# A change to a kernel

A Trainium2 kernel in raw Bass. Each change is traced through the code before it is run; then its result is given, and at the end why.

## The inputs

From the reference program:

~~~python
kernel_name = 'mk_prb_d2_jaxref_r4_60d1b3'
~~~

The reference program's inputs, by name, type and shape:

~~~text
L0_attn_x: float32 [2, 2048, 256]
L0_attn_W_z: float32 [256, 256]
L0_attn_W_params: float32 [96, 256]
L0_attn_conv_w: float32 [256, 1, 4]
L0_attn_W_dt: float32 [256, 64]
L0_attn_b_dt: float32 [256]
L0_attn_A_log: float32 [256, 16]
L0_attn_D: float32 [256]
L0_attn_W_out: float32 [256, 256]
L0_ffn_controller: float32 [256, 16, 4]
L0_ffn_f1: float32 [256, 16, 4, 64]
L0_ffn_f2: float32 [16, 4, 64, 256]
L0_ffn_bias: float32 [16, 4, 64]
L1_attn_fw_Win: float32 [256, 1024]
L1_attn_fw_convw: float32 [512, 4]
L1_attn_fw_convb: float32 [512]
L1_attn_fw_Wx: float32 [512, 48]
L1_attn_fw_Wdt: float32 [16, 512]
L1_attn_fw_bdt: float32 [512]
L1_attn_fw_Alog: float32 [512, 16]
L1_attn_fw_D: float32 [512]
L1_attn_fw_Wout: float32 [512, 256]
L1_attn_bw_Win: float32 [256, 1024]
L1_attn_bw_convw: float32 [512, 4]
L1_attn_bw_convb: float32 [512]
L1_attn_bw_Wx: float32 [512, 48]
L1_attn_bw_Wdt: float32 [16, 512]
L1_attn_bw_bdt: float32 [512]
L1_attn_bw_Alog: float32 [512, 16]
L1_attn_bw_D: float32 [512]
L1_attn_bw_Wout: float32 [512, 256]
L1_attn_fwn_w: float32 [256]
L1_attn_fwn_b: float32 [256]
L1_attn_fin_w: float32 [256]
L1_attn_fin_b: float32 [256]
L1_attn_ff_W1: float32 [256, 512]
L1_attn_ff_b1: float32 [512]
L1_attn_ff_W2: float32 [512, 256]
L1_attn_ff_b2: float32 [256]
L1_ffn_W_exp: float32 [256, 1024]
L1_ffn_b_exp: float32 [1024]
L1_ffn_up_weights: float32 [10, 512, 2, 2]
L1_ffn_up_bias: float32 [1024]
L1_ffn_down_weights: float32 [10, 512, 2, 2]
L1_ffn_W_con: float32 [1024, 256]
L1_ffn_b_con: float32 [256]
L1_ffn_down_bias: float32 [256]
~~~

## The kernel

This version passes the check below. Parts that the changes do not touch are left out, as marked.

~~~python
from contextlib import ExitStack
import concourse.bass as bass
from concourse import mybir
ALU = mybir.AluOpType
ACT = mybir.ActivationFunctionType
F32 = mybir.dt.float32
BF16 = mybir.dt.bfloat16
AX = mybir.AxisListType
P = 128
E = 256
C = E // P
B = 2
L = 2048
T = B * L
TT = 512
TC = 1024
NS = 16
KC = 4
PAD = KC - 1
LP = L + 2 * PAD
GROUPS = 4
UNITS = GROUPS * NS
CREDIT = 2
EPS = 1e-5
ds = bass.ds
class Mem:
# ... lines 27 to 29 left out
    def sb(self, name, shape, dt=F32):
        return self.ctx.enter_context(self.nc.sbuf_tensor(f"{self.tag}_{name}", shape, dt))
    def ps(self, name, shape, dt=F32):
        return self.ctx.enter_context(self.nc.psum_tensor(f"{self.tag}_{name}", shape, dt))
    def sem(self, name):
        Mem.used.append(self.nc.alloc_semaphore(name=f"{self.tag}_{name}"))
# ... lines 36 to 40 left out
def constants(nc, k):
    with ExitStack() as ctx:
# ... lines 43 to 46 left out
        def _(dve):
            dve.memset(k.mean[:], 1.0 / E)
            dve.memset(k.xn[:, :, :, 0:PAD], 0.0)
            dve.memset(k.xn[:, :, :, PAD + L:LP], 0.0).then_inc(zeroed, 1)
# ... lines 51 to 56 left out
def selectors(pool, k, built):
    pool.memset(k.sel[:], 0.0).then_inc(built, 1)
    for part in range(3):
        pool.wait_ge(built, 1 + part)
        pool.affine_select(out=k.sel[:], in_=k.sel[:], compare_op=ALU.not_equal, fill=1.0, base=-32 * part,
                           pattern=[[-1, NS], [0, P]], channel_multiplier=1).then_inc(built, 1)
def layernorm(nc, k, src, load=None, save=None, before=None):
    with ExitStack() as ctx:
# ... lines 65 to 73 left out
        logged, newton, normed, saved = m.sem("logged"), m.sem("newton"), m.sem("normed"), m.sem("saved")
# ... lines 75 to 78 left out
        def over_batches(engine, body):
            if before is None:
                with engine.Fori(0, B) as b:
                    body(b)
            else:
                for b in range(B):
# ... lines 85 to 96 left out
        def _(sp):
            if load is not None:
                def body(b):
                    for q in range(PB):
                        sp.wait_ge(centred, b * (q + 2) + 1)
                        sp.dma_start(src[:, :, ds(b * L + q * TT, TT)],
                                     load.rearrange("(c p) t -> p c t", p=P)[:, :, ds(b * L + q * TT, TT)]
# ... lines 104 to 111 left out
        def _(pool):
            pool.sem_inc(normed, 2)
            def body(b):
                for q in range(PB):
                    i = b * PB + q
                    if save is not None:
                        pool.wait_ge(before.added, 2 + (i + 1))
                        pool.dma_start(save.rearrange("(c p) t -> p c t", p=P)[:, :, ds(b * L + q * TT, TT)],
                                       src[:, :, ds(b * L + q * TT, TT)]).then_inc(saved, 16)
                    pool.wait_ge(newton, 4 + 2 * i + 2)
                    for c in range(C):
                        xs = k.xn[:, c, b, ds(PAD + q * TT, TT)]
                        ins = pool.tensor_tensor(xs, xs, rstd[:, q % 2, :], ALU.mult)
                    ins.then_inc(normed, 1)
            over_batches(pool, body)
            if save is not None:
                pool.wait_ge(saved, 16 * B * PB)
        @block.tensor
        def _(pe):
            if before is not None:
                pe.sem_inc(before.out_ready, 2)
# ... lines 133 to 135 left out
            def body(b):
                def means(q):
# ... lines 138 to 140 left out
                    if before is not None:
                        pe.wait_ge(before.added, 2 + (i + 1))
                    pe.wait_ge(centred, i + 1)
                    for c in range(C):
                        mm = pe.matmul(stat[:, q % 2, :], half_mean[:], src[:, c, ds(b * L + q * TT, TT)],
# ... lines 146 to 157 left out
        def _(act):
            act.preload_act_table_set("natural_log_exp_and_others")
# ... lines 160 to 162 left out
            def body(b):
                def squares(q):
# ... lines 165 to 167 left out
                    act.activation(sq[:, q % 2], k.xn[:, :, b, ds(PAD + q * TT, TT)], ACT.Square,
                                   scale=2.0).then_inc(squared, 1)
                def roots(q):
# ... lines 171 to 173 left out
                    act.activation(logv[:, q % 2, :], var[:, q % 2, :], ACT.Ln, bias=epst[:, 0:1]).then_inc(logged, 1)
# ... lines 175 to 181 left out
        def _(dve):
            dve.memset(epst[:], EPS)
            dve.memset(half_mean[:], 0.5 / E).then_inc(set_up, 1)
            if before is not None:
                dve.sem_inc(before.added, 2)
            dve.sem_inc(centred, 2)
            dve.sem_inc(newton, 4)
            def body(b):
                def centre(q):
                    i = b * PB + q
                    dve.wait_ge(mean_ready, i + 1)
                    for c in range(C):
                        ins = dve.scalar_tensor_tensor(
                            out=k.xn[:, c, b, ds(PAD + q * TT, TT)], in0=src[:, c, ds(b * L + q * TT, TT)], scalar=-0.5,
                            in1=stat[:, q % 2, :], op0=ALU.mult, op1=ALU.add)
                    ins.then_inc(centred, 1)
                def correct(q):
# ... lines 199 to 201 left out
                    dve.scalar_tensor_tensor(out=ra[:, j, :], in0=var[:, j, :], scalar=EPS, in1=r2[:, j, :], op0=ALU.add,
                                             op1=ALU.mult).then_inc(newton, 1)
                    dve.wait_ge(newton, 4 + 2 * i + 1)
                    dve.wait_ge(normed, 1 + i)
                    dve.scalar_tensor_tensor(out=rstd[:, j, :], in0=ra[:, j, :], scalar=-3.0, in1=r0[:, j, :],
                                             op0=ALU.add, op1=ALU.mult).then_inc(newton, 1)
                staggered(centre, correct, before and (lambda q: before.add(dve, b * PB + q, q % 2)))
            over_batches(dve, body)
def scan_counts(it, g):
    return it * UNITS + g * NS
class ScanRing:
    def __init__(self, m):
        banks = m.ps("banks", [P, 8, TT])
        self.banks = banks
# ... lines 216 to 218 left out
        self.drive = m.sb("drive", [P, 3, TC])
        self.h = m.sb("h", [P, 3, TC])
        self.prod = m.sb("prod", [P, 2, TC])
# ... lines 222 to 226 left out
        self.sum_done = m.sem("sum_done")
def flat(ap):
    return ap.rearrange("p a t -> p (a t)")
def dve_credits(dve, r):
    dve.sem_inc(r.scan_done, CREDIT)
def split_rows(dve, step, i, rows, parts, half, mid, rest):
    dve.tensor_copy(parts[0:32, :], rows).then_inc(step, 1)
    dve.wait_ge(step, i * 5 + 1)
    dve.tensor_tensor(rest, rows, parts[0:32, :], ALU.subtract).then_inc(step, 1)
# ... lines 236 to 239 left out
    dve.tensor_tensor(rest, rest, mid, ALU.subtract).then_inc(step, 1)
    dve.wait_ge(step, i * 5 + 4)
    dve.tensor_copy(parts[64:96, :], rest).then_inc(step, 1)
def mixer0(nc, k, acc):
    R = 64
    G = GROUPS
    a = k.a
    H2 = L // TC
# ... lines 248 to 254 left out
    ALL_POOL, ALL_DVE = by_pool(UNITS), by_dve(UNITS)
    c0_rows = nc.dram_tensor("c0_rows", (B * NS, L), F32, kind="Internal").ap()
    blocks = [(c, hf) for c in range(C) for hf in range(H2)]
    with ExitStack() as ctx:
        m = Mem(nc, ctx, "mix0")
        wz, wout = m.sb("wz", [P, C, E]), m.sb("wout", [P, C, E])
        wpar = m.sb("wpar", [P, C, P])
        wdt = m.sb("wdt", [P, E])
        taps, bdt, alog, dcol = m.sb("taps", [P, C, KC]), m.sb("bdt", [P, C]), m.sb("alog", [P, C, NS]), m.sb("dcol", [P, C])
        ea, neg_a, mask, keep = (m.sb(n, [P, C * NS]) for n in ("ea", "neg_a", "mask", "keep"))
# ... lines 265 to 272 stand in the diff
        rows, dtin = shared[0:32, :], shared[64:64 + R, :]
        c_row, diag = m.sb("c_row", [P, TC]), m.sb("diag", [P, 2, P])
        parts = m.sb("parts", [96, L], BF16)
        state = m.sb("state", [P, C * (NS + 1)])
        zs = m.sb("zs", [P, C, L])
        r = ScanRing(m)
        banks = r.banks
        flatb = banks[:].rearrange("p a t -> p (a t)")
        decay = [flat(banks[:, 0:2, :]), flat(banks[:, 2:4, :])]
        y_bank = banks[:, 6:8, :]
# ... lines 283 to 302 stand in the diff
        @block.sync
        def _(sp):
            sp.wait_ge(cleared, 1)
            for dst, src in (
# ... lines 307 to 311 left out
                (taps[:], a["conv_w"].rearrange("(c p) k -> p c k", p=P)),
                (bdt[:], a["b_dt"]),
                (alog[:], a["A_log"].rearrange("(c p) n -> p c n", p=P)),
                (dcol[:], a["D"]),
# ... lines 316 to 322 stand in the diff
                sp.sem_inc(rows_kept, 1)
                for i in range(UNITS):
                    if pooled(i):
                        hf = blocks[i // NS][1]
                        sp.wait_ge(pooled_ready, b * ALL_POOL + (1 + by_pool(i)))
                        sp.dma_start(c_row[:], c0_rows[ds(b * NS + i % NS, 1), hf * TC:(hf + 1) * TC].broadcast_to((P, TC))
                                     ).then_inc(row_loaded, 16)
        @block.gpsimd
# ... lines 331 to 344 stand in the diff
                    pool.wait_ge(mask_ready, b * UNITS + (i + 1))
                    pool.tensor_tensor(r.drive[:, i % 3, :], r.drive[:, i % 3, :], part(du, i // NS),
                                       ALU.add).then_inc(r.drive_ready, 1)
                def products(i):
                    pool.wait_ge(r.scan_done, CREDIT + b * UNITS + (i + 1))
                    pool.wait_ge(row_loaded, b * (16 * ALL_POOL) + 16 * (by_pool(i) + 1))
                    pool.wait_ge(r.sum_done, CREDIT + b * UNITS + (i - 1))
                    pool.tensor_tensor(r.prod[:, i % 2, :], r.h[:, i % 3, :], c_row[:], ALU.mult).then_inc(pooled_ready, 1)
                drives(0)
                for i in range(UNITS):
                    if i + 1 < UNITS:
# ... lines 356 to 359 left out
        def _(act):
            act.preload_act_table_set("natural_log_exp_and_others")
            act.wait_ge(loaded, LOADS)
            act.activation(ea[:], alog[:].rearrange("p c n -> p (c n)"), ACT.Exp).then_inc(ea_ready, 1)
# ... lines 364 to 373 stand in the diff
                act.wait_ge(rows_kept, b + 1)
                act.activation(dtin, flatb[64:128, 0:L], ACT.Copy).then_inc(par_kept, 1)
                act.activation(rows, flatb[0:32, 0:L], ACT.Copy).then_inc(par_kept, 1)
                for c in range(C):
# ... lines 378 to 404 stand in the diff
                    act.activation(r.drive[:, i % 3, :], part(dd, i // NS), ACT.Copy,
                                   scale=mask[:, at:at + 1]).then_inc(mask_ready, 1)
                def decays(i):
                    c = blocks[i // NS][0]
                    at = c * NS + i % NS
                    act.activation(decay[i % 2], part(dt, i // NS), ACT.Exp, scale=neg_a[:, at:at + 1]).then_inc(r.decay_ready, 1)
                def save_state(i):
# ... lines 412 to 415 left out
                    act.wait_ge(r.scan_done, CREDIT + b * UNITS + (i + 1))
                    act.activation(state[:, at:at + 1], r.h[:, i % 3, TC - 1:TC], ACT.Copy).then_inc(saved, 1)
                def diagonal(i):
                    at = blocks[i // NS][0] * NS + i % NS
# ... lines 420 to 427 stand in the diff
                        masked(i + 1)
                    if i:
                        save_state(i - 1)
                    if pooled(i):
                        diagonal(i)
        @block.vector
        def _(dve):
            dve.memset(wpar[:], 0.0).then_inc(cleared, 1)
            dve.memset(one[:], 1.0)
            dve.sem_inc(added, 3)
# ... lines 438 to 440 left out
            dve.tensor_scalar(neg_a[:], ea[:], -1.0, None, ALU.mult).then_inc(setup, 1)
            dve.tensor_scalar(mask[:], ea[:], 1e-5, None, ALU.is_lt).then_inc(setup, 1)
            dve.wait_ge(setup, 2)
            dve.tensor_scalar(keep[:], mask[:], -1.0, 1.0, ALU.mult, ALU.add).then_inc(setup, 1)
            dve.tensor_scalar(den[:], neg_a[:], 1e-10, None, ALU.add).then_inc(setup, 1)
            dve.wait_ge(setup, 4)
            dve.tensor_tensor(den[:], den[:], mask[:], ALU.subtract).then_inc(setup, 1)
            dve.wait_ge(setup, 5)
            dve.reciprocal(rec[:], den[:]).then_inc(setup, 1)
            dve.wait_ge(setup, 6)
            dve.tensor_tensor(rsum[:], rec[:], keep[:], ALU.mult).then_inc(setup, 1)
            dve.wait_ge(setup, 7)
# ... lines 453 to 459 stand in the diff
                        if t == 1:
                            dve.wait_ge(tap0, b * C + (c + 1))
                        else:
# ... lines 463 to 498 stand in the diff
                        dve.wait_ge(rs_ready, b * G + (g + 1))
# ... lines 500 to 514 stand in the diff
                    dve.wait_ge(r.decay_ready, b * UNITS + (i + 1))
                    dve.wait_ge(r.drive_ready, b * UNITS + (i + 1))
                    if i >= 3:
                        if pooled(i - 3):
                            dve.wait_ge(pooled_ready, b * ALL_POOL + (1 + by_pool(i - 2)))
                        else:
                            dve.wait_ge(r.prod_ready, b * ALL_DVE + by_dve(i - 2))
                        if not blocks[(i - 3) // NS][1]:
                            dve.wait_ge(saved, b * (C * NS) + (blocks[(i - 3) // NS][0] * NS + (i - 3) % NS + 1))
                    if hf:
                        dve.wait_ge(saved, b * (C * NS) + (c * NS + i % NS + 1))
                    dve.tensor_tensor_scan(r.h[:, i % 3, :], decay[i % 2], r.drive[:, i % 3, :], state[:, at:at + 1],
                                           ALU.mult, ALU.add).then_inc(r.scan_done, 1)
                def products(i):
                    at = blocks[i // NS][0] * NS + i % NS
                    dve.wait_ge(r.scan_done, CREDIT + b * UNITS + (i + 1))
                    dve.wait_ge(r.chat_ready, b * ALL_DVE + by_dve(i + 1))
                    dve.wait_ge(r.sum_done, CREDIT + b * UNITS + i - 1 if i else CREDIT + b * UNITS)
                    dve.scalar_tensor_tensor(out=r.prod[:, i % 2, :], in0=r.h[:, i % 3, :], scalar=reff[:, at:at + 1],
                                             in1=flat(r.chat), op0=ALU.mult, op1=ALU.mult).then_inc(r.prod_ready, 1)
                def gate_y(g):
                    yg = part(u, g, 1)
                    dve.wait_ge(r.sum_done, CREDIT + scan_counts(b, g) + NS)
                    dve.tensor_tensor(yg, flat(y_bank), yg, ALU.subtract).then_inc(y_step, 1)
                    dve.wait_ge(y_step, b * G + (g + 1))
                    dve.wait_ge(gate_ready, b * G + (g + 1))
                    dve.tensor_tensor(yg, yg, part(zs, g), ALU.mult).then_inc(gated, 1)
                scans(0)
                for i in range(UNITS):
                    if i + 1 < UNITS:
                        scans(i + 1)
                    if not pooled(i):
                        products(i)
# ... lines 548 to 558 stand in the diff
            pe.sem_inc(out_ready, 1)
            pe.wait_ge(loaded, LOADS)
            pe.wait_ge(setup, SETUP)
            for c in range(C):
# ... lines 563 to 578 stand in the diff
                    for q in range(2):
                        mm = pe.matmul(banks[:, dt_bank[g % 2] + q, :], wdt[64:64 + R, c * P:(c + 1) * P],
                                       dtin[:, hf * TC + q * TT:hf * TC + (q + 1) * TT], start=True, stop=True)
                    mm.then_inc(dt_ready, 1)
                def row_sums(g):
                    c, hf = blocks[g]
                    for q in range(2):
                        o = hf * TC + q * TT
# ... lines 587 to 598 stand in the diff
                    else:
                        pe.wait_ge(gate_ready, b * G + (g - 1))
                    for q in range(2):
                        for kk in range(C):
                            mm = pe.matmul(banks[:, z_bank[g] + q, :], wz[:, kk, c * P:(c + 1) * P],
# ... lines 604 to 609 stand in the diff
                def spread_c(i):
                    hf = blocks[i // NS][1]
                    for q in range(2):
                        o = hf * TC + q * TT
                        mm = pe.matmul(r.chat[:, q, :], k.sel[:, i % NS, :], parts[:, o:o + TT], start=True, stop=True)
                    mm.then_inc(r.chat_ready, 1)
                def add(i):
                    which = diag[:, by_pool(i) % 2, :] if pooled(i) else k.ident[:]
                    for q in range(2):
                        mm = pe.matmul(y_bank[:, q, :], which, r.prod[:, i % 2, q * TT:(q + 1) * TT],
                                       start=i % NS == 0, stop=True, skip_group_check=True)
                    mm.then_inc(r.sum_done, 1)
                spread_c(0)
                for i in range(UNITS):
# ... lines 624 to 626 left out
                    else:
                        pe.wait_ge(r.prod_ready, b * ALL_DVE + by_dve(i + 1))
                        after = i + 1 + pooled(i + 1)
                        if after < UNITS:
                            spread_c(after)
                    if i % NS == 0 and i:
                        pe.wait_ge(gated, b * G + i // NS)
                    add(i)
                pe.wait_ge(gated, b * G + 3)
                for n in range(G):
                    hf, c = n // C, n % C
                    if n == 2:
                        pe.wait_ge(gated, b * G + G)
                    for q in range(2):
                        o = 1 + hf * TC + q * TT
# ... lines 642 to 644 left out
                    mm.then_inc(out_ready, 1)
def experts0(nc, k, acc):
    GS, SL, F = 16, 64, 64
    NG = L // GS
    QG = TT // GS
    NQ = L // TT
# ... lines 651 to 654 left out
    z = nc.dram_tensor("slot_outputs", (B, NG, SL, E), F32, kind="Internal").ap()
    with ExitStack() as keep:
        perm_t = Mem(nc, keep, "exp").sb("perm_t", [P, T])
        with ExitStack() as ctx:
            m = Mem(nc, ctx, "exa")
            ctrl, bias = m.sb("ctrl", [P, C, P]), m.sb("bias", [P, SL // 2])
# ... lines 661 to 671 left out
            banks = m.ps("banks", [P, 8, TT])
# ... lines 673 to 681 left out
            def _(sp):
                ctl = a["controller"].rearrange("(c p) m -> p c m", p=P)
                for dst, src in ((ctrl[:, :, 0:SL], ctl), (ctrl[:, :, SL:P], ctl), (bias[:], a["bias"]),
# ... lines 685 to 688 left out
                for n in range(B * NE):
# ... lines 690 to 697 left out
            def _(pool):
                for n in range(B * NE):
# ... lines 700 to 705 left out
                for r in range(KEPT):
                    pool.wait_ge(stored[r], 16 * (2 * B * NE // KEPT))
# ... lines 708 to 712 left out
            def _(act):
# ... lines 714 to 716 left out
                def keep_tokens(i):
# ... lines 718 to 722 left out
                    act.activation(work[:, i % 2, :], flat(banks[:, 1:3, :]), ACT.Copy).then_inc(xtok_ready, 1)
                def keep_selected(i, hh):
# ... lines 725 to 727 left out
                    for v in (0, 1):
                        for c in range(C):
                            to, of = selected(i, hh, v, c)
                            ins = act.activation(to, of, ACT.Copy)
                    ins.then_inc(act_sel, 1)
# ... lines 733 to 740 left out
                for b in range(B):
# ... lines 742 to 749 left out
            def _(dve):
# ... lines 751 to 756 left out
                def choose(i):
                    lg = banks[:, 0, :].rearrange("p (g t) -> p g t", t=GS)
# ... lines 759 to 762 left out
                    dve.tensor_tensor(ltg, lg, tie[:], ALU.add).then_inc(pstep, 1)
# ... lines 764 to 772 left out
                    dve.tensor_tensor(pq[:].rearrange("p (g t) -> p g t", t=GS), ltg, parity[:],
                                      ALU.mult).then_inc(perm_ready, 1)
# ... lines 775 to 779 left out
                def keep_selected(i, hh):
# ... lines 781 to 783 left out
                    for v in (2, 3):
                        for c in range(C):
                            to, of = selected(i, hh, v, c)
                            ins = dve.tensor_copy(to, of)
                    ins.then_inc(dve_sel, 1)
                def relu(n):
# ... lines 790 to 794 left out
                    dve.tensor_tensor(inner[:, j], hidden[j].rearrange("p (s g) -> p s g", g=P),
                                      bias[:, at:at + EG // 2].unsqueeze(2).broadcast_to([P, EG // 2, P]),
# ... lines 797 to 821 left out
            def _(pe):
# ... lines 823 to 832 left out
                def turn(i):
# ... lines 834 to 911 left out
        layernorm(nc, k, acc, save=k.x1, before=Combine(acc, perm_t, z, k.ident[:]))
class Combine:
    def __init__(self, acc, perm_t, z, ident):
        self.acc, self.perm_t, self.z, self.ident = acc, perm_t, z, ident
    def place(self, m):
# ... lines 917 to 921 left out
        (self.tok_ready, self.tok_kept, self.out_ready, self.added) = (m.sem(n) for n in (
            "tok_ready tok_kept out_ready added").split())
    def load(self, sp, i, i2, j):
        zr = self.z.rearrange("b (q r h) s d -> (h s) (b q) r d", h=2, r=TT // 32)
        sp.wait_ge(self.tok_ready, 8 + i * 4 - 4)
        sp.dma_start(self.zp[:, j], zr[:, ds(i, 1)].rearrange("p q r d -> p (q r) d")).then_inc(self.z_loaded[j], 16)
    def products(self, pe, i, i2, j):
        pe.wait_ge(self.z_loaded[j], i2 * 16 + 16)
        def turned(q):
            pe.wait_ge(self.tok_kept, 2 + i * 4 + (q + 1))
            if q == 0:
                pe.wait_ge(self.added, i + 2)
# ... lines 934 to 944 left out
        turned(3).then_inc(self.out_ready, 1)
    def keep(self, act, i, j):
        for q in range(4):
            act.wait_ge(self.tok_ready, 8 + i * 4 + (q + 1))
            act.wait_ge(self.out_ready, 2 + i - 1)
            act.activation(self.tok[:, j, q, :], self.by_token[:, q % 2, 0:E], ACT.Copy).then_inc(self.tok_kept, 1)
    def add(self, dve, i, j):
        dve.wait_ge(self.out_ready, 2 + (i + 1))
        ac = self.acc[:, :, ds(i * TT, TT)]
        dve.tensor_tensor(ac, self.out[:], ac, ALU.add).then_inc(self.added, 1)
# ... lines 955 to 981 left out
def mixer1(nc, k):
# ... lines 983 to 987 left out
    SLOTS, HR = 4, 3
# ... lines 989 to 1014 left out
    with ExitStack() as ctx:
# ... lines 1016 to 1023 left out
        one, eps, zero = m.sb("one", [P, 1]), m.sb("eps", [P, 1]), m.sb("zero", [P, PAD])
# ... lines 1025 to 1032 left out
        side_in, prod = m.sb("side_in", [P, 3, TC]), m.sb("prod", [P, 2, TC])
        h = m.sb("h", [P, HR, TC])
        x = m.sb("x", [P, 2, PAD + TC])
        lin, ex = (m.sb(n, [P, TC])[:] for n in ("lin", "ex"))
# ... lines 1037 to 1040 left out
        banks = m.ps("banks", [P, 8, TT])
        drive = [flat(banks[:, 2:4, :]), flat(banks[:, 4:6, :])]
        y_bank = banks[:, 6:8, :]
        (loaded, cleared, ea_ready, setup, averaged, in_loaded, wdt_loaded, wz_loaded, wout_loaded, wout_ready,
# ... lines 1045 to 1047 left out
         exp_done, one_more, log_done, soft_step, soft_done, dtu_ready) = (m.sem(n) for n in (
# ... lines 1049 to 1067 left out
        def _(sp):
# ... lines 1069 to 1095 left out
            def load_yf(p, hf):
                if not way(p):
                    return
                if p + 1 < NP and hf == 0:
                    sp.wait_ge(soft_done, (p + 2) * MB)
# ... lines 1101 to 1160 left out
        def _(pool):
            def times_u(p, g, hf):
                pool.wait_ge(soft_done, p * MB + g + 1)
                pool.wait_ge(u_ready, p * MB + g + 1)
                ins = pool.tensor_tensor(half(dtu[:, g, :], hf), half(dt[:, g, :], hf), half(u[:, p % 2, g, :], hf), ALU.mult)
                if hf:
                    ins.then_inc(dtu_ready, 1)
            def product(un):
# ... lines 1169 to 1171 left out
                if un >= 2:
                    pool.wait_ge(sum_done, un - 1)
                pool.tensor_tensor(prod[:, un % 2, :], spread[:, i % SLOTS, :], h[:, un % HR, :],
                                   ALU.mult).then_inc(prod_ready, 1)
            def drives(un, hf):
# ... lines 1177 to 1182 left out
                ins = pool.tensor_tensor(half(side_in[:, 2, :], hf), half(spread[:, i % SLOTS, :], hf),
                                         half(dtu[:, g % MB, :], hf), ALU.mult)
                if hf:
                    ins.then_inc(pooled_ready, 1)
# ... lines 1187 to 1203 left out
        def _(act):
# ... lines 1205 to 1211 left out
            def decays(un):
# ... lines 1213 to 1215 left out
                if at % NS == 0:
                    act.wait_ge(soft_done, p * MB + at // NS + 1)
# ... lines 1218 to 1245 left out
            def skip(p, g):
                if p or g:
                    act.wait_ge(gated, p * MB + g)
                else:
                    act.wait_ge(y_opened, 1)
                act.activation(flat(y_bank), u[:, p % 2, g, :], ACT.Copy, scale=small[:, way(p), 2, g:g + 1]).then_inc(skip_done, 1)
            def silu_u(p, g):
                act.wait_ge(tap_done, p * 12 + 3 * (g + 1))
                act.activation(u[:, p % 2, g, :], u[:, p % 2, g, :], ACT.Silu).then_inc(u_ready, 1)
            def silu_z(p, g):
                act.wait_ge(skip_done, p * MB + g + 1)
                for hf in range(2):
                    key = ("z", p, g, hf)
                    act.wait_ge(full[steps.bank(*key)], steps.full(*key))
                    act.activation(half(u[:, p % 2, g, :], hf), side_bank(*key), ACT.Silu).then_inc(free[steps.bank(*key)], 1)
# ... lines 1261 to 1281 left out
            def soft_in(p, g):
                i = p * MB + g
                if i:
                    act.wait_ge(soft_done, i)
                if g == 0 and p >= WAY + 2:
                    act.wait_ge(y_out, 2 * (p - 1))
                bias = small[:, way(p), 1, g:g + 1]
                for hf in range(2):
# ... lines 1290 to 1292 left out
                    act.activation(half(ex, hf), side_bank(*key), ACT.Abs, bias=bias).then_inc(free[steps.bank(*key)], 1)
            def soft_exp(p, g):
# ... lines 1295 to 1297 left out
                act.activation(ex, ex, ACT.Exp, scale=-1.0).then_inc(exp_done, 1)
            def soft_log(p, g):
                i = p * MB + g
                act.wait_ge(exp_done, i + 1)
# ... lines 1302 to 1304 left out
                act.activation(dt[:, g, :], ex, ACT.Identity, bias=one[:]).then_inc(one_more, 1)
# ... lines 1306 to 1308 left out
                act.activation(dtu[:, g, :], ex, ACT.Ln, bias=one[:]).then_inc(log_done, 1)
# ... lines 1310 to 1317 left out
            def roots(p, hf):
# ... lines 1319 to 1324 left out
                act.activation(logv[:], side_bank(*key), ACT.Ln, bias=eps[:]).then_inc(logged, 1)
# ... lines 1326 to 1394 left out
        def _(dve):
            def centre_wout(count):
                dve.tensor_reduce(wsum[:], wout[:], axis=AX.X, op=ALU.add).then_inc(averaged, 1)
                dve.wait_ge(averaged, 2 * count + 1)
                dve.tensor_scalar(wsum[:], wsum[:], -1.0 / E, None, ALU.mult).then_inc(averaged, 1)
                dve.wait_ge(averaged, 2 * count + 2)
                for g in range(MB):
                    ins = dve.tensor_scalar(wout[:, g, :], wout[:, g, :], wsum[:, g:g + 1], None, ALU.add)
                ins.then_inc(wout_ready, 1)
# ... lines 1404 to 1412 left out
            def rest_of(p, hf):
# ... lines 1414 to 1417 left out
                dve.tensor_tensor(half(rest, hf), side_bank(*key)[0:32, :], half(parts[0:32, p % 2, :], hf),
                                  ALU.subtract).then_inc(free[steps.bank(*key)], 1)
# ... lines 1420 to 1452 left out
            def normed(p, hf, c):
# ... lines 1454 to 1456 left out
                ins = dve.scalar_tensor_tensor(out=res[:, hf, c, :], in0=res[:, hf, c, :], scalar=norm_s[:, 0, c:c + 1],
# ... lines 1458 to 1462 left out
            def joined(p, hf, c):
# ... lines 1464 to 1468 left out
                ins = dve.scalar_tensor_tensor(out=res[:, hf, c, :], in0=res[:, hf, c, :], scalar=norm_s[:, 1, c:c + 1],
# ... lines 1470 to 1550 left out
        def _(pe):
# ... lines 1552 to 1578 left out
            def step_rows(p, g):
                if p == WAY and g == 0:
                    pe.wait_ge(wdt_loaded, 16)
                if g == 0:
                    pe.wait_ge(high, 2 * p + 2)
                for hf in range(2):
                    bank = into("dt", p, g, hf)
                    mm = pe.matmul(bank, wdt[64:64 + R, g * P:(g + 1) * P], half(dtin, hf), start=True, stop=True)
                    done(mm, "dt", p, g, hf)
# ... lines 1588 to 1672 left out
def last(nc, k, out):
# ... lines 1674 to 1679 left out
    with ExitStack() as ctx:
# ... lines 1681 to 1692 left out
        banks = m.ps("banks", [P, 8, TT])
# ... lines 1694 to 1803 left out
        def _(dve):
# ... lines 1805 to 1815 left out
            def lanes(first, end):
                for s in range(first, end):
# ... lines 1818 to 1823 left out
                    for w in range(2):
                        one = mat[:, (2 * s + w) % 4, :]
# ... lines 1826 to 1829 left out
            def residual(i):
                dve.wait_ge(ff_ready, i + 1)
                dve.wait_ge(y_loaded[i % 2], 16 * (i // 2 + 1))
                for c in range(C):
                    ins = dve.scalar_tensor_tensor(out=base[:, i, c, :], in0=banks[:, 4 + c, :], scalar=vec[:, 0, c:c + 1],
                                                   in1=y[:, i % 2, c, :], op0=ALU.add, op1=ALU.add)
                ins.then_inc(summed, 1)
            def centre(i):
                dve.wait_ge(mean_ready, i + 1)
                dve.wait_ge(summed, i + 1)
                for c in range(C):
                    ins = dve.tensor_tensor(base[:, i, c, :], base[:, i, c, :], banks[:, 6, :], ALU.subtract)
                ins.then_inc(centred, 1)
            def finish(i):
# ... lines 1844 to 1858 left out
                for c in range(C):
                    dve.wait_ge(newton, 5 * i + 4 + c)
                    ins = dve.scalar_tensor_tensor(out=base[:, i, c, :], in0=base[:, i, c, :], scalar=add_b[:, c:c + 1],
# ... lines 1862 to 1865 left out
            for n in range(LANE):
                s = 1 << n
                for side in range(2):
                    ins = dve.tensor_copy(swap[:, n, :].rearrange("p (a two s) -> p a two s", two=2, s=s)[:, :, side, :],
# ... lines 1870 to 1903 left out
            for i in range(NT):
                dve.wait_ge(down_ready, i + 1)
                dve.wait_ge(finished, i + 1)
                for c in range(C):
                    ins = dve.tensor_tensor(base[:, i, c, :], banks[:, 4 + 2 * (i % 2) + c, :], base[:, i, c, :], ALU.add)
# ... lines 1909 to 2014 left out
def program(nc, a, out):
    Mem.used = []
    with ExitStack() as ctx:
# ... lines 2018 to 2027 left out
        with ExitStack() as first:
            acc = Mem(nc, first, "first").sb("acc", [P, C, T])
# ... lines 2030 to 2088 left out
~~~

## The check

Each version is built for the chip and then run in the instruction-level simulator with its race detector on. The run must end, and the outputs must be finite and agree with the reference within bounds. A version can fail by a data race, a semaphore race, a deadlock, NaN or inf, wrong values, a read of memory that it has not written, or a refusal by the build. The simulator fills memory that was never written with NaN and refuses most reads of bytes that still belong to an earlier tile.

## Change 1, to the kernel above

~~~diff
--- before.py
+++ after.py
@@ -265,8 +265,7 @@
         den, rec, reff, rsum = (m.sb(n, [P, C * NS]) for n in ("den", "rec", "reff", "rsum"))
         rsum_t = m.sb("rsum_t", [NS, C, P])
         one = m.sb("one", [P, 1])
-        u = m.sb("u", [P, C, L + 1])
-        dt = m.sb("dt", [P, C, L + 1])
+        turns = [m.sb(f"turn{j}", [P, C, L + 1]) for j in range(B)]
         du = m.sb("du", [P, C, L])
         dd = m.sb("dd", [P, C, L])
         shared = m.sb("shared", [P, L])
@@ -283,20 +282,24 @@
         z_bank = [4, 6, 4, 6]
         dt_bank = [4, 6]
         rs_bank = [0, 2]
-        lin, ex, lg, off = ([r.drive[:, 0, :], r.prod[:, 0, :]], [r.drive[:, 1, :], r.prod[:, 1, :]],
-                            [r.h[:, 0, :], zs[:, 1, 0:TC]], [r.h[:, 1, :], zs[:, 1, TC:L]])
+        lin, ex, lg = ([r.drive[:, 0, :], r.prod[:, 0, :]], [r.drive[:, 1, :], r.prod[:, 1, :]],
+                       [r.h[:, 0, :], r.h[:, 1, :]])
         mid, rest = dd[0:32, 0, 0:L // 2].bitcast(BF16), dd[0:32, 1, :]
         (loaded, cleared, ea_ready, setup, rs_turned, rs_kept, tap0, tap_done, u_ready, par_ready, par_kept, split,
-         dt_ready, abs_done, exp_done, log_done, soft_step, log_sum, soft_done, u_first, du_ready, shaped, step_ready,
+         dt_ready, abs_done, exp_done, one_more, log_done, soft_step, soft_done, u_first, du_ready, shaped, step_ready,
          rs_ready, mask_ready, saved, z_ready, gate_ready, y_step, gated, out_ready, added, sel_built,
          pooled_ready, row_loaded, rows_stored, rows_kept, diag_ready) = (m.sem(n) for n in (
              "loaded cleared ea_ready setup rs_turned rs_kept tap0 tap_done u_ready par_ready par_kept split "
-             "dt_ready abs_done exp_done log_done soft_step log_sum soft_done u_first du_ready shaped step_ready "
+             "dt_ready abs_done exp_done one_more log_done soft_step soft_done u_first du_ready shaped step_ready "
              "rs_ready mask_ready saved z_ready gate_ready y_step gated out_ready added sel_built "
              "pooled_ready row_loaded rows_stored rows_kept diag_ready").split())
         SETUP = 9
         LOADS = 9 * 16
         block = ctx.enter_context(nc.Block())
+        def u_of(b):
+            return turns[b % 2]
+        def dt_of(b):
+            return turns[1 - b % 2]
         def part(x, g, first=0):
             c, hf = blocks[g]
             return x[:, c, first + hf * TC:first + (hf + 1) * TC]
@@ -316,7 +319,7 @@
             ):
                 sp.dma_start(dst, src).then_inc(loaded, 16)
             sp.sem_inc(rows_kept, 1)
-            with sp.Fori(0, B) as b:
+            for b in range(B):
                 sp.wait_ge(par_kept, b * 2 + 2)
                 sp.dma_start(c0_rows[ds(b * NS, NS), :], rows[0:NS, :]).then_inc(rows_stored, 16)
                 sp.wait_ge(rows_stored, b * 16 + 16)
@@ -331,14 +334,9 @@
         def _(pool):
             selectors(pool, k, sel_built)
             pool.sem_inc(pooled_ready, 1)
-            with pool.Fori(0, B) as b:
-                def log_add(g):
-                    pool.wait_ge(log_done, b * G + (g + 1))
-                    pool.wait_ge(soft_step, b * 2 * G + 2 * (g + 1))
-                    pool.tensor_tensor(lg[g % 2], lg[g % 2], off[g % 2], ALU.add).then_inc(log_sum, 1)
+            for b in range(B):
+                u = u_of(b)
                 for c in range(C):
-                    log_add(H2 * c)
-                    log_add(H2 * c + 1)
                     pool.wait_ge(u_first, b * C + (c + 1))
                     pool.tensor_tensor(du[:, c, :], u[:, c, 1:L + 1], u[:, c, 0:L], ALU.subtract).then_inc(du_ready, 1)
                 def drives(i):
@@ -364,10 +362,9 @@
             act.wait_ge(rs_turned, 1)
             act.activation(rsum_t[:], banks[0:NS, 0, 0:C * P].rearrange("n (c p) -> n c p", c=C),
                            ACT.Copy).then_inc(rs_kept, 1)
-            with act.Fori(0, B) as b:
+            for b in range(B):
+                u, dt = u_of(b), dt_of(b)
                 act.wait_ge(r.scan_done, CREDIT + b * UNITS)
-                act.wait_ge(r.sum_done, CREDIT + b * UNITS)
-                act.wait_ge(out_ready, 1 + b * G)
                 for c in range(C):
                     act.activation(u[:, c, 1:L + 1], k.xn[:, c, b, 0:L], ACT.Copy, scale=taps[:, c, 0:1]).then_inc(tap0, 1)
                 act.wait_ge(par_ready, b + 1)
@@ -378,27 +375,30 @@
                     act.wait_ge(tap_done, b * 6 + 3 * (c + 1))
                     act.activation(u[:, c, 1:L + 1], u[:, c, 1:L + 1], ACT.Silu).then_inc(u_ready, 1)
                 act.preload_act_table_set("natural_log_exp_and_others")
+                act.wait_ge(r.sum_done, CREDIT + b * UNITS)
+                act.wait_ge(out_ready, 1 + b * G)
                 for g in range(G):
-                    s = g % 2
+                    s, n = g % 2, b * G + g
                     x = flatb[:, dt_bank[s] * TT:dt_bank[s] * TT + TC]
                     c = blocks[g][0]
-                    act.wait_ge(dt_ready, b * G + (g + 1))
+                    act.wait_ge(dt_ready, n + 1)
                     if g > 1:
-                        act.wait_ge(soft_done, b * G + (g - 1))
+                        act.wait_ge(soft_done, n - 1)
                     act.activation(lin[s], x, ACT.Identity, bias=bdt[:, c:c + 1])
                     act.activation(ex[s], x, ACT.Abs, bias=bdt[:, c:c + 1]).then_inc(abs_done, 1)
-                    act.wait_ge(abs_done, b * G + (g + 1))
+                    act.wait_ge(abs_done, n + 1)
                     act.activation(ex[s], ex[s], ACT.Exp, scale=-1.0).then_inc(exp_done, 1)
-                    act.wait_ge(exp_done, b * G + (g + 1))
+                    act.wait_ge(exp_done, n + 1)
+                    act.activation(part(dt, g, 1), ex[s], ACT.Identity, bias=one[:, 0:1]).then_inc(one_more, 1)
                     act.activation(lg[s], ex[s], ACT.Ln, bias=one[:, 0:1]).then_inc(log_done, 1)
-                act.preload_act_table_set("silu_and_others")
-                for g in range(G):
-                    act.wait_ge(z_ready, b * G + (g + 1))
-                    if g == 2:
-                        act.wait_ge(soft_done, b * G + G)
-                    act.activation(part(zs, g), flatb[:, z_bank[g] * TT:z_bank[g] * TT + TC], ACT.Silu).then_inc(gate_ready, 1)
-                act.preload_act_table_set("natural_log_exp_and_others")
-                act.wait_ge(step_ready, b + 1)
+                def gates():
+                    act.preload_act_table_set("silu_and_others")
+                    for g in range(G):
+                        act.wait_ge(z_ready, b * G + (g + 1))
+                        if g == 0 and b:
+                            act.wait_ge(gated, b * G)
+                        act.activation(part(zs, g), flatb[:, z_bank[g] * TT:z_bank[g] * TT + TC], ACT.Silu).then_inc(gate_ready, 1)
+                    act.preload_act_table_set("natural_log_exp_and_others")
                 def masked(i):
                     c = blocks[i // NS][0]
                     at = c * NS + i % NS
@@ -420,8 +420,13 @@
                     act.wait_ge(r.sum_done, CREDIT + b * UNITS + (i - 2))
                     act.activation(diag[:, by_pool(i) % 2, :], k.ident[:], ACT.Copy,
                                    scale=reff[:, at:at + 1]).then_inc(diag_ready, 1)
+                act.wait_ge(soft_done, b * G + G)
+                act.wait_ge(step_ready, b * C + 1)
                 masked(0)
                 for i in range(UNITS):
+                    if i == 1:
+                        gates()
+                        act.wait_ge(step_ready, b * C + C)
                     act.wait_ge(r.scan_done, CREDIT + b * UNITS + (i - 1) if i else CREDIT + b * UNITS)
                     decays(i)
                     if i + 1 < UNITS:
@@ -453,7 +458,13 @@
             dve.tensor_tensor(reff[:], rsum[:], mask[:], ALU.add).then_inc(setup, 1)
             dve.memset(state[:], 0.0).then_inc(setup, 1)
             dve.wait_ge(setup, SETUP)
-            with dve.Fori(0, B) as b:
+            def add_out(b, n):
+                hf, c = n // C, n % C
+                dve.wait_ge(out_ready, 1 + b * G + (n + 1))
+                ac = acc[:, c, b * L + hf * TC:b * L + (hf + 1) * TC]
+                dve.tensor_tensor(ac, flat(banks[:, 2 * n:2 * n + 2, :]), ac, ALU.add).then_inc(added, 1)
+            for b in range(B):
+                u, dt = u_of(b), dt_of(b)
                 for c in range(C):
                     uc = u[:, c, 1:L + 1]
                     for t in range(1, KC):
@@ -463,36 +474,41 @@
                             dve.wait_ge(tap_done, b * 6 + (3 * c + t - 1))
                         dve.scalar_tensor_tensor(out=uc, in0=k.xn[:, c, b, t:t + L], scalar=taps[:, c, t:t + 1],
                                                  in1=uc, op0=ALU.mult, op1=ALU.add).then_inc(tap_done, 1)
+                    if b:
+                        add_out(b - 1, 2 * c)
+                        add_out(b - 1, 2 * c + 1)
                 dve.wait_ge(par_kept, b * 2 + 2)
                 split_rows(dve, split, b, rows, parts, None, mid, rest)
                 for c in range(C):
                     dve.wait_ge(u_ready, b * C + (c + 1))
                     dve.tensor_copy(u[:, c, 0:1], u[:, c, 1:2]).then_inc(u_first, 1)
+                if b:
+                    dve.wait_ge(saved, b * C * NS)
                 for c in range(C):
                     dve.wait_ge(u_first, b * C + (c + 1))
                     dve.tensor_scalar(state[:, 1 + c * (NS + 1):(c + 1) * (NS + 1)], keep[:, c * NS:(c + 1) * NS],
                                       u[:, c, 0:1], None, ALU.mult)
                 dve.wait_ge(split, b * 5 + 5)
-                def rounded_off(g):
-                    s = g % 2
-                    dve.wait_ge(exp_done, b * G + (g + 1))
-                    if g > 1:
-                        dve.wait_ge(log_sum, b * G + (g - 1))
-                    dve.tensor_scalar(off[s], ex[s], 1.0, -1.0, ALU.add, ALU.add).then_inc(soft_step, 1)
-                    dve.wait_ge(soft_step, b * 2 * G + (2 * g + 1))
-                    dve.scalar_tensor_tensor(out=off[s], in0=off[s], scalar=-1.0, in1=ex[s], op0=ALU.mult,
-                                             op1=ALU.add).then_inc(soft_step, 1)
                 def step_size(g):
-                    dve.wait_ge(log_sum, b * G + (g + 1))
-                    dve.scalar_tensor_tensor(out=part(dt, g, 1), in0=lin[g % 2], scalar=0.0, in1=lg[g % 2], op0=ALU.max,
+                    s, n = g % 2, b * G + g
+                    now = part(dt, g, 1)
+                    dve.wait_ge(one_more, n + 1)
+                    dve.scalar_tensor_tensor(out=now, in0=now, scalar=-1.0, in1=ex[s], op0=ALU.add,
+                                             op1=ALU.subtract).then_inc(soft_step, 1)
+                    dve.wait_ge(log_done, n + 1)
+                    dve.wait_ge(soft_step, 2 * n + 1)
+                    dve.tensor_tensor(lg[s], lg[s], now, ALU.subtract).then_inc(soft_step, 1)
+                    dve.wait_ge(soft_step, 2 * n + 2)
+                    dve.scalar_tensor_tensor(out=now, in0=lin[s], scalar=0.0, in1=lg[s], op0=ALU.max,
                                              op1=ALU.add).then_inc(soft_done, 1)
                 def shape(c):
+                    n = b * C + c
                     dve.wait_ge(soft_done, b * G + 2 * (c + 1))
                     dve.tensor_copy(dt[:, c, 0:1], dt[:, c, 1:2]).then_inc(shaped, 1)
-                    dve.wait_ge(shaped, b * 2 * C + (2 * c + 1))
+                    dve.wait_ge(shaped, 2 * n + 1)
                     dve.tensor_tensor(dd[:, c, :], u[:, c, 0:L], dt[:, c, 0:L], ALU.mult).then_inc(shaped, 1)
-                    dve.wait_ge(shaped, b * 2 * C + (2 * c + 2))
-                    dve.wait_ge(du_ready, b * C + (c + 1))
+                    dve.wait_ge(shaped, 2 * n + 2)
+                    dve.wait_ge(du_ready, n + 1)
                     dve.tensor_tensor(dd[:, c, :], dd[:, c, :], du[:, c, :], ALU.subtract)
                     for hf in range(H2):
                         g = c * H2 + hf
@@ -500,15 +516,12 @@
                         rs = flatb[:, rs_bank[g % 2] * TT:rs_bank[g % 2] * TT + TC]
                         ins = dve.scalar_tensor_tensor(out=part(u, g, 1), in0=rs, scalar=dcol[:, c:c + 1],
                                                        in1=part(u, g, 1), op0=ALU.subtract, op1=ALU.mult)
-                    return ins
+                    ins.then_inc(step_ready, 1)
                 for c in range(C):
-                    rounded_off(H2 * c)
-                    rounded_off(H2 * c + 1)
                     step_size(H2 * c)
                     step_size(H2 * c + 1)
-                    ins = shape(c)
-                ins.then_inc(step_ready, 1)
-                dve.wait_ge(step_ready, b + 1)
+                    shape(c)
+                dve.wait_ge(step_ready, b * C + C)
                 def scans(i):
                     c, hf = blocks[i // NS]
                     at = c * (NS + 1) + i % NS + 1
@@ -548,11 +561,8 @@
                     if i % NS == 0 and i:
                         gate_y(i // NS - 1)
                 gate_y(G - 1)
-                for n in range(G):
-                    hf, c = n // C, n % C
-                    dve.wait_ge(out_ready, 1 + b * G + (n + 1))
-                    ac = acc[:, c, ds(b * L + hf * TC, TC)]
-                    dve.tensor_tensor(ac, flat(banks[:, 2 * n:2 * n + 2, :]), ac, ALU.add).then_inc(added, 1)
+            for n in range(G):
+                add_out(B - 1, n)
         @block.tensor
         def _(pe):
             pe.sem_inc(r.sum_done, CREDIT)
@@ -563,16 +573,19 @@
                 mm = pe.transpose(banks[0:NS, 0, c * P:(c + 1) * P], rsum[:, c * NS:(c + 1) * NS], k.ident[:])
             mm.then_inc(rs_turned, 1)
             pe.wait_ge(rs_kept, 1)
-            with pe.Fori(0, B) as b:
-                pe.wait_ge(added, 3 + b * G - 2)
+            for b in range(B):
+                u, dt = u_of(b), dt_of(b)
+                if b:
+                    pe.wait_ge(added, 3 + b * G - 2)
                 for q in range(4):
                     for c in range(C):
                         mm = pe.matmul(banks[:, q, :], wpar[:, c, :], k.xn[:, c, b, PAD + q * TT:PAD + (q + 1) * TT],
                                        start=c == 0, stop=c == C - 1)
                 mm.then_inc(par_ready, 1)
-                pe.wait_ge(par_kept, b * 2 + 2)
-                pe.wait_ge(added, 3 + b * G)
-                for g in range(G):
+                if b:
+                    pe.wait_ge(added, 3 + b * G)
+                pe.wait_ge(par_kept, b * 2 + 1)
+                def step_rows(g):
                     c, hf = blocks[g]
                     if g > 1:
                         pe.wait_ge(abs_done, b * G + (g - 1))
@@ -587,12 +600,7 @@
                         mm = pe.matmul(banks[:, rs_bank[g % 2] + q, :], rsum_t[:, c, :], rows[0:NS, o:o + TT],
                                        start=True, stop=True)
                     mm.then_inc(rs_ready, 1)
-                row_sums(0)
-                row_sums(1)
-                pe.wait_ge(soft_step, b * 2 * G + 2 * H2 + 1)
-                row_sums(2)
-                row_sums(3)
-                for g in range(G):
+                def gate_rows(g):
                     c, hf = blocks[g]
                     if g < 2:
                         pe.wait_ge(abs_done, b * G + (g + 3))
@@ -604,6 +612,21 @@
                                            k.xn[:, kk, b, hf * TC + q * TT + PAD:hf * TC + (q + 1) * TT + PAD],
                                            start=kk == 0, stop=kk == C - 1)
                     mm.then_inc(z_ready, 1)
+                step_rows(0)
+                step_rows(1)
+                pe.wait_ge(par_kept, b * 2 + 2)
+                row_sums(0)
+                row_sums(1)
+                step_rows(2)
+                step_rows(3)
+                gate_rows(0)
+                gate_rows(1)
+                pe.wait_ge(step_ready, b * C + 1)
+                row_sums(2)
+                row_sums(3)
+                pe.wait_ge(step_ready, b * C + C)
+                gate_rows(2)
+                gate_rows(3)
                 pe.wait_ge(sel_built, 4)
                 pe.wait_ge(split, b * 5 + 5)
                 pe.wait_ge(gate_ready, b * G + G)
~~~

### Trace

Step 1. The hunks in order.
- Hunk 265: `u` and `dt` become `turns[0]`, `turns[1]`, each `[P, C, L + 1]`; total size is unchanged.
- Hunk 283: `off` goes; `lg` becomes `r.h` slots 0 and 1; `log_sum` is replaced by `one_more`; `u_of` and `dt_of` swap the two buffers by batch.
- Hunk 316: the SP loop is unrolled.
- Hunk 331: the Pool loses `log_add`.
- Hunk 364: ACT waits for `sum_done` and `out_ready` after the silu of `u` instead of before tap 0.
- Hunk 378: ACT gains an Identity write into `part(dt, g, 1)`; the z gates become `gates()`.
- Hunk 420: ACT waits for `soft_done` and `step_ready >= b*C+1`, and runs `gates()` at `i == 1`, then waits for `step_ready >= b*C+C`.
- Hunks 453 to 548: DVE does the softplus correction alone, increments `step_ready` once per `shape`, and moves `add_out` of batch 0 into batch 1.
- Hunks 563 to 604: PE reorders `step_rows`, `row_sums` and `gate_rows`, touching banks 0-3 (rs) and 4-7 (dt, z).

Step 2. Do the swapped buffers collide across batches? At b=0, `u` is `turns[0]` and `dt` is `turns[1]`. At b=1, tap 0 writes `turns[1]`. Its last readers are ACT's own `decays(63)` and DVE's `shape`. ACT waits `r.scan_done >= CREDIT + 64`, and scan 63 waited for `decay_ready` 64. At b=1, `dt` is `turns[0]`, which the output matmuls of batch 0 read. ACT's Identity follows `act.wait_ge(out_ready, 1 + b * G)`, value 5, so all four output blocks are finished. The swap holds.

Step 3. Scratch `lin`, `ex`, `lg`. They are drive slots 0 and 1, prod slots 0 and 1, and h slots 0 and 1. At b=1, ACT waits `sum_done >= CREDIT + 64`, so every product has been consumed and thus every h read by a product is over. For g=2, `act.wait_ge(soft_done, n - 1)` is value 1 at b=0, so the g=0 scratch has been read. In `step_size(0)`, `now` is read after `one_more` 1; `lg` is read after `log_done` 1; the two corrections are separated by `soft_step` 1 and 2. `lin` has no increment of its own, but it precedes the Abs in ACT's strict FIFO and the later increments cover it. Nothing is open here.

Step 4. DVE and PE at the batch boundary. `added` starts at 3. PE at b=1 waits for 5, then writes banks 0-3 for `par_ready`. DVE reaches `add_out(0, 0)` and `add_out(0, 1)` after the c=0 taps, which need only `tap0` and `tap_done`. The next two adds bring `added` to 7, and PE waits for 7 before `step_rows` touches banks 4-7. There is no cycle: the output matmuls of batch 0 precede these on PE. `par_kept >= b*2+1` covers `dtin`, because ACT copies `dtin` first, and `row_sums(0)` waits for `b*2+2`.

Step 5. Can the new PE order deadlock? `step_rows(2)` needs `abs_done` 1, which ACT gives at g=0. `gate_rows(0)` and `gate_rows(1)` need `abs_done` 3 and 4. These need `soft_done` 1 and 2 from DVE, which depend on ACT and, through it, on PE's earlier `step_rows(0)` and `step_rows(1)`. `shape(0)` needs `rs_ready` 2 (issued earlier) and `du_ready` 1 from the Pool, which needs only `u_first` 1. `gate_rows(2)` waits for `gate_ready` 1, which comes from `gates()` at `i == 1`. ACT arrives there after `masked(0)`, `decays(0)` and `masked(1)`. The opening lines of `masked` are left out; no printed line makes those depend on the z gates. The chain moves forward.

Step 6. Which banks are busy when `decays(0)` runs? Take b=0. ACT does:
`act.wait_ge(soft_done, b * G + G)` → 4,
`act.wait_ge(step_ready, b * C + 1)` → 1,
`masked(0)`, then at i=0 `scan_done >= CREDIT` (already true), then `decays(0)`.
That writes `decay[0] = flat(banks[:, 0:2, :])`, all of banks 0 and 1, on 128 partitions.

PE meanwhile does `pe.wait_ge(step_ready, b * C + 1)` → 1, then `row_sums(2)`, which writes `banks[:, rs_bank[g % 2] + q, :]` with `rs_bank = [0, 2]`, so banks 0 and 1. `row_sums(3)` takes banks 2 and 3.

DVE does `shape(0)` (step_ready 1), `step_size(2)`, `step_size(3)` (soft_done 4), then `shape(1)`. For g=2, `shape(1)` waits for `rs_ready` 3 and reads `rs = flatb[:, 0:TC]`, banks 0 and 1, before giving `step_ready` 2.

Step 7. Does any wait order ACT's write against these? The question is whether `soft_done` 4 implies that `shape(1)` has finished. It does not: `step_size(3)` comes before `shape(1)` on DVE. `step_ready` 1 covers only the reads of g=0 and g=1. The wait for `step_ready >= b * C + C` is inside `if i == 1`, after `decays(0)`. On PE, `row_sums(2)` follows `step_ready` 1 and `gate_rows(1)`, with no wait on `decay_ready`. So ACT's write to banks 0-1 is unordered against both PE's write and DVE's read of the same banks.

Step 8. Might a hidden path exist? `decays` is printed whole and has no wait, and its caller's wait is the `scan_done` one. `masked(0)` has left-out lines, but its visible operands are `dd`, `mask` and drive slot 0, none tied to the row sums. `shape(1)` reads `dd[:, 1, :]` and `decays(0)` reads `part(dt, 0)`, so data dependence gives no order either. The same pattern recurs at b=1 with `step_ready` 3 against 4. The PSUM page of the Trainium skill states that two engines on one bank and quadrant at once collide and are not arbitrated. Beyond the collision, whichever of `row_sums(2)` and `decays(0)` lands last spoils the other's data.

Step 9. The remaining places. `decays(1)` writes banks 2-3 after `step_ready` 2, so it is safe from `row_sums(3)`. In `gates()`, `zs` is rewritten at b=1 after `gated` 4. The z banks 4-7 are read by ACT before `spread_c(0)`, which waits for `gate_ready >= b * G + G`. State writes at b=1 follow `saved` 32. `drive[:, 0]`, written by `masked(0)`, was `lin[0]`, released by `soft_done` 4. These close.

Step 10. Weighing. The only fault found is the use of banks 0-1 by `decays(0)` beside `row_sums(2)` and the read in `shape(1)`. It is missing an order on every schedule and appears in the first batch, before any output value could be compared. Wrong values would be the secondary effect. With the race detector on, the forecast is a data race on PSUM.

Verdict before the run: it fails with a data race (chance of passing: 4 in 100).

### Result

The version failed with a data race.

~~~text
PsumBankConflict: PSUM bank conflict (core 0): Activation WRITE(mix0_banks) and the earlier PE WRITE(mix0_banks) both use PSUM bank 0, partitions 0-31, and nothing orders them: the earlier instruction is PE instruction #63 and engine Activation is only synchronized with PE instructions through #54.
Prior Instruction I-3182 :  PE Matmult wait:S[mix0_step_ready]>=1 out=[dt.float32@mix0_banks_set:[[4096, 128], [1, 512]]] in=[dt.float32@mix0_shared_set:[[2048, 16], [1, 512]], dt.float32@mix0_rsum_t_set+128:[[256, 16], [1, 128]]] start_tensor_calc=True stop_tensor_calc=True tile_size=(32, 128) tile_position=(0, 0) 
Current Instruction I-1243 : ACT Activation wait:S[mix0_scan_done]>=2 out=[dt.float32@mix0_banks_set:[[4096, 128], [1, 1024]]] in=[dt.float32@mix0_turn1_set:[[4098, 128], [1, 1024]], 0, dt.float32@mix0_neg_a_set:[[32, 128], [1, 1]], 0] func=ActivationFunctionType.Exp  update:S[mix0_decay_ready]++1
~~~

## Trying a fix

Steps 6 and 7 already found it. The message's I-1243, waiting on `mix0_scan_done` >= 2 and reading `turn1`, is `decays(0)` of batch 0. I-3182, waiting on `mix0_step_ready` >= 1, is `row_sums(2)`, PE #63; Activation knows PE only through #54. Both meet in bank 0. `step_ready` 2 must precede `decays(0)`.

~~~diff
--- before.py
+++ after.py
@@ -424,8 +424,8 @@
                 act.wait_ge(step_ready, b * C + 1)
                 masked(0)
+                act.wait_ge(step_ready, b * C + C)
                 for i in range(UNITS):
                     if i == 1:
                         gates()
-                        act.wait_ge(step_ready, b * C + C)
                     act.wait_ge(r.scan_done, CREDIT + b * UNITS + (i - 1) if i else CREDIT + b * UNITS)
                     decays(i)
~~~

DVE gives `step_ready` `b * C + C` after waiting for `rs_ready` of all four row sums and reading them, so `decays(0)` follows both uses of banks 0 and 1. `shape(1)` needs softplus results, Pool differences and `row_sums(3)`, none of which wait for `decays(0)` or `gates()`, so no cycle appears. The moved wait still precedes every later decay. A second fault at the batch boundary or in a left-out line is the remaining risk. Chance of passing: 86 in 100.

The patched version passed the check.

The pass confirms that the moved wait orders `decays(0)` behind the row sums; the patched version was not run on a chip. The patch cures the fault and keeps the change's split count for `masked(0)`. Given up is the overlap of `shape(1)` with `masked(1)`, which reads only c = 0, with `decays(0)` while g = 3 is read from banks 2 and 3, and with the first two gates of `gates()`, whose rows PE issues before its waits for `step_ready`. The count named as 2 is 4 in batch 1. The printed lines show no other place to mend.

## Why change 1 failed

The deciding rule is the PSUM page's, and the simulator enforces it: two engines on one bank and quadrant need an order, reads included. Before the change, DVE incremented `step_ready` once per batch, after both shapes, and ACT waited for `b + 1` before any decay. A chip could be harmed, by a collision or overwritten data; not run there.

The trace in hindsight. The forecast was right. Steps 6 and 7 decided it, and they hold. Steps 5 and 8 are wrong that lines of `masked` are left out: the hunk at 378 ends at line 404 with its opening lines, and the kernel prints the rest from line 405, so `masked` is seen whole and has no wait. Their conclusions stand. Step 9, on the banks of `spread_c(0)`, leans on left-out lines, since the place of `r.chat` is not printed. The patched version differs from the failing one only in the place of one wait, which settles in the simulator the doubts about swapped buffers, scratch reuse and deadlock in steps 2 to 5 and 9. The unordered `shape(1)` read, which the message does not name, is removed by the same wait.

To carry over. When one completion semaphore is split into finer counts, list every PSUM bank and every SBUF buffer that the remaining work of the later counts still uses. Check that another engine's first new access to such a bank in a shared quadrant, read or write, and its first conflicting access to such a buffer, is ordered after that work, by the count that frees it or by another chain of waits.
